# A change to a kernel

A Trainium2 kernel in raw Bass. Each change is traced through the code before it is run; then its result is given, and at the end why.

## The inputs

The reference program's inputs, by name, type and shape:

~~~text
x: float32 [2, 128, 512]
ctx_1024: float32 [2, 2048, 512]
mask_BxS2_bk0: bool [2, 2048]
L0_xattn_g1: float32 [512]
L0_xattn_b1: float32 [512]
L0_xattn_g2: float32 [512]
L0_xattn_b2: float32 [512]
L0_xattn_Wq: float32 [512, 1024]
L0_xattn_Wkv: float32 [512, 2048]
L0_xattn_Wout: float32 [1024, 512]
L0_attn_qw: float32 [512, 512]
L0_attn_kw: float32 [512, 512]
L0_attn_vw: float32 [512, 512]
L0_attn_ow: float32 [512, 512]
L0_ffn_Wg: float32 [512, 2048]
L0_ffn_bg: float32 [2048]
L0_ffn_Wu: float32 [512, 2048]
L0_ffn_bu: float32 [2048]
L0_ffn_Wd: float32 [2048, 512]
L0_ffn_bd: float32 [512]
L0_ffn_Wq: float32 [512, 512]
L0_ffn_keys: float32 [4, 64, 2, 64]
L0_ffn_down_embed: float32 [2048, 512]
L0_ffn_up_embed: float32 [2048, 512]
~~~

## The kernel

This version passes the check below. Parts that the changes do not touch are left out, as marked.

~~~python
from contextlib import ExitStack
import numpy as np
import concourse.bass as bass
from concourse import mybir
F32 = mybir.dt.float32
F32R = mybir.dt.float32r
U8 = mybir.dt.uint8
U32 = mybir.dt.uint32
ALU = mybir.AluOpType
ACT = mybir.ActivationFunctionType
AX = mybir.AxisListType
P = 128
EPS = 1e-5
HI, LO = 0, 1
def perceiver_layer(nc, x, ctx1024, mask, g1, b1, g2, b2, Wq, Wkv, Wout, qw, kw, vw, ow,
                    Wg, bg, Wu, bu, Wd, bd, fWq, keys, down, up, rope_cos, rope_sin, causal, select, out):
    B, L, D = x.shape
    N = ctx1024.shape[1]
    KD = D // P
    INNER = Wq.shape[1]
    DH = 64
    H = INNER // DH
    CW = 512
    NT = CW // P
    ROUNDS = N // CW
    HG = 4
# ... lines 27 to 29 left out
    XSC = DH ** -0.5
    SH, SD = 16, D // 16
    SSC = SD ** -0.5
    BIG = 1e30
    T2 = B * L
    F = Wg.shape[1]
    NEXP = down.shape[0]
    NK = 64
    RH = 4
    ETS = NEXP // P
    assert (B, L, D, N, F, NEXP) == (2, 128, 512, 2048, 2048, 2048)
    with ExitStack() as stack:
        def sb(name, shape, dt=F32):
            return stack.enter_context(nc.sbuf_tensor(name, shape, dt))
        def sem(name):
            return stack.enter_context(nc.semaphore(name))
        W = sb("W", [P, 16384], F32R)
        with nc.sbuf_tensor("QA", [P, 8192], F32R) as QA:
            pass
        with nc.sbuf_tensor("OTA", [P, 4096], F32R) as OTA:
            pass
        tail = sb("tail", [P, 4096])
        late = sb("late", [P, 4096])
        XA = sb("XA", [P, 8192], F32R)
        KV = sb("KV", [P, 8192], F32R)
        raw = sb("raw", [P, 2048])
        work = sb("work", [P, 2048])
        xst = sb("xst", [P, CW])
        PT = sb("PT", [P, 2, 2, CW], F32R)
        O = sb("O", [P, B, INNER])
        xres = sb("xres", [P, B, D])
# ... lines 61 to 66 stand in the diff
        rstd = sb("rstd", [P, 4])
        half = sb("half", [P, 4])
        mold = sb("mold", [P, B, H])
        mcur = sb("mcur", [P, 2, HG])
        negm = sb("negm", [P, 2, HG])
# ... lines 72 to 75 left out
        small = sb("small", [P, 64])
        pS = stack.enter_context(nc.psum_tensor("pS", [P, 2, 512], F32))
        pJ = stack.enter_context(nc.psum_tensor("pJ", [P, 2, 512], F32))
        pT = stack.enter_context(nc.psum_tensor("pT", [P, 2, 512], F32))
        pV = stack.enter_context(nc.psum_tensor("pV", [P, 512], F32))
        pX = stack.enter_context(nc.psum_tensor("pX", [P, 512], F32))
# ... lines 82 to 87 left out
        SP = work[:, 0:1024].rearrange("p (c n) -> p c n", c=2)
# ... lines 89 to 91 left out
        Of = O[:, :, :].rearrange("p b n -> p (b n)")
        Kg1, Kb1, Kg2, Kb2, Kbg, Kbu = 0, 4, 8, 12, 16, 32
        d_x = sem("d_x"); d_vec = sem("d_vec"); d_wq = sem("d_wq"); d_wkv = [sem("d_wkvA"), sem("d_wkvB")]
        d_raw = sem("d_raw"); d_mask = sem("d_mask")
        s_ident = sem("s_ident"); s_zero = sem("s_zero"); s_vt = sem("s_vt"); s_vec = sem("s_vec")
        s_wqh = sem("s_wqh"); s_wql = sem("s_wql"); s_wkvh = sem("s_wkvh"); s_wkvl = sem("s_wkvl")
        s_q = sem("s_q"); s_qh = sem("s_qh"); s_ql = sem("s_ql")
        s_stat = sem("s_stat"); s_rst = sem("s_rst"); s_lat = sem("s_lat"); s_latn = sem("s_latn"); s_bn = sem("s_bn"); s_ch = sem("s_chain")
        s_norm = sem("s_norm"); s_xtr = sem("s_xtr"); s_xh = sem("s_xh"); s_xT = sem("s_xT")
        s_mb = sem("s_mb")
        s_qk = sem("s_qk"); s_ttr = sem("s_ttr"); s_negm = sem("s_negm"); s_exp = sem("s_exp")
# ... lines 103 to 114 stand in the diff
        s_gu = sem("s_gu"); s_ge = sem("s_ge"); s_gur = sem("s_gur"); s_a = sem("s_a"); s_ah = sem("s_ah"); s_al = sem("s_al"); s_mo = sem("s_mo")
        s_dve2 = sem("s_dve2"); s_tk = sem("s_tk"); s_tke = sem("s_tke"); s_gn = sem("s_gn"); s_pl = sem("s_pl"); s_simc = sem("s_simc"); s_gt = sem("s_gt"); s_gh = sem("s_gh"); s_gl = sem("s_gl")
        s_selr = sem("s_selr"); s_iota = sem("s_iota")
        s_gd = sem("s_gd"); s_gexp = sem("s_gexp"); s_md = sem("s_md"); s_hs = sem("s_hs"); s_hs1 = sem("s_hs1"); s_dt = sem("s_dt"); s_dh = sem("s_dh"); s_dl = sem("s_dl")
        s_w = sem("s_w"); s_we = sem("s_we"); s_wr = sem("s_wr"); s_c = sem("s_c"); s_chi = sem("s_chi"); s_cl = sem("s_cl"); s_eo = sem("s_eo")
        s_ex = sem("s_ex"); s_exe = sem("s_exe"); s_fin = sem("s_fin")
        w4 = lambda w: w.rearrange("(k p) n -> p k n", p=P)
        blocks = [w4(Wout)[:, 0:4, :], w4(Wout)[:, 4:8, :], w4(qw), w4(kw), w4(vw), w4(ow), w4(fWq)]
# ... lines 123 to 128 left out
        FB = 7
        EB = FB + 12
        is_down = lambda n: n >= EB and (n - EB) % 2 == 0
        n_split = lambda n: sum(not is_down(m) for m in range(n))
        stage_of = lambda n: 0 if n < 2 else n if n < 4 else 1 - n % 2
        users = lambda n: [m for m in range(n) if stage_of(m) == stage_of(n)]
        staged = lambda n: (raw[:, :], work[:, :], late[:, 0:2048], late[:, 2048:4096])[stage_of(n)]
        slot_of = lambda n: 5 if n == 0 else (n - 1) % 4 if n < FB else (2, 3, 0, 4, 1)[(n - FB) % 5]
        slot = lambda n, part: (XA[:, 4096:8192] if slot_of(n) == 4 else XA[:, 0:4096] if slot_of(n) == 5 else W[:, 4096 * slot_of(n):4096 * slot_of(n) + 4096])[
# ... lines 138 to 148 left out
        def slot_free(eng, n):
            before = [m for m in range(n) if slot_of(m) == slot_of(n)]
            if before or slot_of(n) == 4:
                wait_used(eng, before[-1] if before else 5)
            elif n > 0:
                eng.wait_ge(s_proj, LAT + STEPS * ROUNDS)
            else:
                eng.wait_ge(s_proj, LAT + STEPS * ROUNDS - STEPS // 2)
        slot4 = lambda n, part: slot(n, part).rearrange("p (k n) -> p k n", k=4)
        def wait_staged(eng, n):
            eng.wait_ge(d_w[stage_of(n)], 16 * (len(users(n)) + 1))
        OT = OTA[:, :].rearrange("p (s c t) -> p s c t", s=2, c=8)
        HT = XA[:, 0:2048].rearrange("p (s c t) -> p s c t", s=2, c=4)
        QTs = XA[:, 2048:4096].rearrange("p (s c t) -> p s c t", s=2, c=4)
        AT = XA[:, 4096:6144].rearrange("p (s c t) -> p s c t", s=2, c=4)
        VV = XA[:, 6144:8192].rearrange("p (s b n) -> p s b n", s=2, b=B)
        KB = KV[:, :].rearrange("p (s c b h t) -> p s c b h t", s=2, c=4, b=B, h=4)
        rope = sb("rope", [P, 2, 16])
        cmask = sb("cmask", [P, P])
        QR = late[:, 0:1024].rearrange("p (b n) -> p b n", b=B)
        KR = late[:, 1024:2048].rearrange("p (b n) -> p b n", b=B)
        RTMP = late[:, 2048:3072].rearrange("p (i h e) -> p i h e", i=4, h=SH)
        SM = late[:, 3072:4096].rearrange("p (c n) -> p c n", c=2)
        hn = Of[:, 0:1024].rearrange("p (b n) -> p b n", b=B)
        an = Of[:, 1024:2048].rearrange("p (b n) -> p b n", b=B)
# ... lines 174 to 186 left out
        CM = late[:, 1536:1792]
        EXC = late[:, 1792:2048]
        EQ = late[:, 2048:4096]
        EW, MW = late[:, 2048:3072], late[:, 3072:4096]
# ... lines 191 to 196 stand in the diff
        WC = tail[:, 3072:3584].rearrange("p (c n) -> p c n", c=2)
        V8, IXF, VALS, EV, N8 = (tail[:, a:b] for a, b in ((3584, 3648), (3648, 3712), (3712, 3744), (3744, 3776), (3776, 3808)))
        ZS, OFF, EXB = tail[:, 3808:3812], tail[:, 3812:3816], tail[:, 3816:3818]
        IOTA, W8, GE = tail[:, 3818:3882], tail[:, 3882:3890], tail[:, 3890:3922]
        IX = sb("IX", [P, 64], U32)
# ... lines 202 to 225 left out
        def kv_copy(i, par, lat, s, op):
            src = pJ[:, i % 2, 0:T2 if lat else CW]
# ... lines 228 to 233 left out
        def _(sp):
# ... lines 235 to 273 left out
            for n in order:
                if n == FB + 2:
                    sp.wait_ge(s_pv2, 8)
                    sp.dma_start(EQ, select).then_inc(d_sel, 16)
                    for side in range(2):
                        sp.dma_start(xst[0:NK, 256 * side:256 * side + 256].rearrange("k (h n) -> k h n", h=RH),
                                     keys.rearrange("h k p n -> p k h n")[side]).then_inc(d_key, 16)
                if n == FB + 4:
                    sp.wait_ge(s_tt, 14)
                    sp.dma_start(hn[:, 0, :], bd.partition_broadcast(P)).then_inc(d_bd, 16)
                if n == 0:
                    sp.wait_ge(s_xtr, 4 * 2 * ROUNDS + 4)
                if n == 2:
# ... lines 287 to 298 stand in the diff
            sp.wait_ge(d_out, 16)
        @block.gpsimd
        def _(pool):
            gp = nc.gpsimd
            gp.memset(ident[:, :], 0.0).then_inc(s_ident, 1)
            gp.memset(half[:, :], -0.5).then_inc(s_zero, 1)
            gp.memset(QA[:, :].bitcast(U32), 0).then_inc(s_zero, 1)
# ... lines 306 to 315 left out
            def split_lo(n):
                pool.wait_ge(s_whi, n_split(n) + 1)
                gp.tensor_tensor(slot(n, LO), staged(n), slot(n, HI).bitcast(F32), ALU.subtract).then_inc(s_wlo, 1)
# ... lines 319 to 333 left out
            def unit(it, u, first):
# ... lines 335 to 347 left out
                else:
                    pool.wait_ge(s_alpha, U - UNITS + 1)
                    gp.tensor_tensor(lsum[:, b, hs], lsum[:, b, hs], alpha[:, par, :], ALU.mult).then_inc(s_lt, 1)
                    ov = O[:, b, 256 * g:256 * g + 256].rearrange("p (h e) -> p h e", h=HG)
# ... lines 352 to 354 left out
            def round_(it, first, last):
                for u in range(UNITS):
# ... lines 357 to 364 left out
                    unit(it, u, first)
                    if last and u == G:
                        split_lo(0)
            round_(0, True, False)
# ... lines 369 to 385 stand in the diff
            gp.iota(W8, [[-1, 8]], base=8, channel_multiplier=0, allow_small_or_imprecise_dtypes=True)
            gp.memset(delta[:, :], 0.0).then_inc(s_iota, 1)
            pool.wait_ge(s_iota, 1)
            gp.memset(delta[:, P - 1:P], 1.0).then_inc(s_iota, 1)
            split_lo(FB + 2)
            for ft in range(16):
# ... lines 392 to 399 stand in the diff
                if e >= 2:
                    pool.wait_ge(s_c, e - 1)
                gp.tensor_tensor(HS[:, e % 2, :], MW[:, 0:256], MW[:, 256:512], ALU.add).then_inc(s_hs, 1)
        @block.scalar
        def _(act):
# ... lines 405 to 410 stand in the diff
            def wkv_hi(k):
                act.wait_ge(d_wkv[k % 2], 16 * (k // 2 + 1))
                ac.activation(WKV[:, HI, k, :], (raw[:, :], Of)[k % 2], ACT.Copy).then_inc(s_wkvh, 1)
            def x_evac(e, k, c, n, kg, kb):
# ... lines 415 to 420 left out
            def split_hi(n, quarter=None):
                if not quarter:
                    wait_staged(act, n)
                    slot_free(act, n)
                cs = slice(0, 2048) if quarter is None else slice(512 * quarter, 512 * quarter + 512)
                ins = ac.activation(slot(n, HI)[:, cs], staged(n)[:, cs], ACT.Copy)
                if quarter in (None, 3):
                    ins.then_inc(s_whi, 1)
# ... lines 429 to 447 left out
            def round_(it, first, last):
# ... lines 449 to 460 left out
                for t in range(STEPS):
# ... lines 462 to 467 left out
                    ac.activation(SP[:, t % 2, 0:w], SP[:, t % 2, 0:w], ACT.Exp, bias=negm[:, par, i:i + 1],
                                  scale=XSC, accum_out=rs[:, par, i:i + 1]).then_inc(s_exp, 1)
# ... lines 470 to 485 left out
            round_(0, True, False)
            with act.Fori(1, ROUNDS) as it:
                round_(it, False, False)
            round_(ROUNDS, False, True)
# ... lines 490 to 560 stand in the diff
                if ft < 10 and j == 1:
                    act.wait_ge(s_tk, 3 * (ft // 5) + 1)
                    ac.activation(EV, EV, ACT.Exp).then_inc(s_tke, 1)
                if ft < 10 and j == 2:
                    act.wait_ge(s_tk, 3 * (ft // 5) + 2)
                    ac.activation(ZS, ZS, ACT.Ln).then_inc(s_tke, 1)
# ... lines 567 to 574 left out
            def front(e):
# ... lines 576 to 579 left out
                ac.activation(slot(n, HI)[:, 512 * (e % 4):512 * (e % 4) + 512], pS[:, 0, :], ACT.Copy).then_inc(s_dh, 1)
                act.wait_ge(s_gd, e + 1)
                if e >= 1:
                    act.wait_ge(s_md, e)
                ac.activation(EW, pJ[:, :, :].rearrange("p a n -> p (a n)"), ACT.Exp).then_inc(s_gexp, 1)
            front(0)
# ... lines 586 to 593 stand in the diff
                ac.activation(WE, pS[:, 1, 0:T2], ACT.Tanh, scale=0.5).then_inc(s_we, 1)
                act.wait_ge(s_c, e + 1)
                if e >= 2:
                    act.wait_ge(s_eo, e - 1)
                ac.activation(GT[:, e % 2, HI, :], WC[:, e % 2, :], ACT.Copy).then_inc(s_chi, 1)
        @block.vector
        def _(dve):
            ve = nc.vector
            links = [0]
            def link(ins):
                links[0] += 1
                ins.then_inc(s_ch, 1)
                dve.wait_ge(s_ch, links[0])
            def low(dst, src, hi):
                return ve.tensor_tensor(dst, src, hi.bitcast(F32), ALU.subtract)
# ... lines 609 to 624 left out
            for j in range(2):
                dve.wait_ge(s_wqh, j + 1)
                src = (raw[:, :].rearrange("p (k n) -> p k n", k=2), O[:, :, :])[j]
# ... lines 628 to 645 left out
            def round_(it, first, last):
# ... lines 647 to 662 left out
                for t in range(STEPS):
# ... lines 664 to 709 left out
                    if prep and t % 16 == 6:
                        dve.wait_ge(d_mask, 16 * r + 16)
                        passed(dve)
                        ve.tensor_scalar(MB[:, 1 - c, :], mraw[:, :], BIG, -BIG, ALU.mult, ALU.add).then_inc(s_mb, 1)
                pt_lo(STEPS - 1)
                add_output(UNITS - 1)
            round_(0, True, False)
            with dve.Fori(1, ROUNDS) as it:
# ... lines 718 to 819 stand in the diff
            for b in range(B):
                dve.wait_ge(s_sim, b + 1)
                ve.tensor_copy(SIM[:, b, :], pJ[:, b, :]).then_inc(s_simc, 1)
            dve.wait_ge(s_simc, 2)
            dve.wait_ge(d_bd, 16)
# ... lines 825 to 834 left out
            def top_sides(b):
                for s in range(2):
                    for h in range(RH):
                        col = 256 * s + NK * h
                        last = ve.max(V8v[:, s, h, :], SIM[:, b, col:col + NK])
                link(last)
                for s in range(2):
                    for h in range(RH):
                        col = 256 * s + NK * h
# ... lines 844 to 879 left out
            def place_y(b):
# ... lines 881 to 883 left out
                ve.tensor_scalar(RN[:, :, NK:P], RN[:, :, NK:P], -8.0, None, ALU.add).then_inc(s_gn, 1)
                ve.tensor_scalar(GE, IXFv[:, 0, :], float(NEXP // NK), None, ALU.is_ge)
                dve.wait_ge(s_tke, 3 * b + 3)
                link(ve.tensor_tensor(EXC, EXC, CM, ALU.mult))
                e8 = EXC.rearrange("p (n k) -> p n k", k=8)
                link(ve.tensor_tensor(e8, e8, GE.unsqueeze(2).broadcast_to([P, 32, 8]), ALU.mult))
                link(ve.tensor_reduce(EXB[:, b:b + 1], EXC, AX.X, ALU.add))
# ... lines 891 to 898 stand in the diff
                    (top_sides, top_sums, softmax_sum, place_x, place_y)[ft % 5](ft // 5)
                if ft in (6, 11):
                    b = ft // 11
                    dve.wait_ge(s_gh, b + 1)
                    low(GX[:, LO, :, b, :], pJ[:, b, :].rearrange("p (h t) -> p h t", h=RH), GX[:, HI, :, b, :]).then_inc(s_gl, 1)
# ... lines 904 to 909 left out
            def front(e):
                n = EB + 2 * (e // 4)
                cs = slice(512 * (e % 4), 512 * (e % 4) + 512)
# ... lines 913 to 920 left out
            for e in range(ETS):
# ... lines 922 to 924 left out
                link(ve.scalar_tensor_tensor(out=WR_, in0=WE, scalar=1.0, in1=pS[:, 1, 0:T2], op0=ALU.add, op1=ALU.mult))
                dve.wait_ge(s_hs, e + 1)
                if e == ETS - 1:
                    link(ve.tensor_tensor(HS[:, e % 2, :], HS[:, e % 2, :], EXT, ALU.add))
                ve.scalar_tensor_tensor(out=WC[:, e % 2, :], in0=WR_, scalar=0.5, in1=HS[:, e % 2, :],
# ... lines 930 to 935 stand in the diff
            last.then_inc(s_fin, 1)
        @block.tensor
        def _(pe):
            te = nc.tensor
            def product(dst, a, b, start, stop):
                te.matmul(dst, a(HI), b(HI), start=start, stop=False)
                te.matmul(dst, a(HI), b(LO), start=False, stop=False)
                return te.matmul(dst, a(LO), b(HI), start=False, stop=stop)
# ... lines 944 to 1043 left out
            round_(0, True, False)
            with pe.Fori(1, ROUNDS) as it:
                round_(it, False, False)
            round_(ROUNDS, False, True)
# ... lines 1048 to 1103 stand in the diff
                    last = product((pV, pX)[b][:, col:col + SD], lambda s: PT[:, n % 2, s, P * h:P * h + P],
                                   lambda s: VV[:, s, b, col:col + SD], True, True)
                last.then_inc(s_pv2, 1)
            pe.wait_ge(s_vl, 2)
            scores(0)
# ... lines 1109 to 1127 stand in the diff
                    last = product(pS[:, m // 2, T2 * (m % 2):T2 * (m % 2) + T2],
                                   lambda s: slot4(6, s)[:, k, P * m:P * m + P], lambda s: HT[:, s, k, :], k == 0, k == 3)
                if m % 2:
                    last.then_inc(s_q2, 1)
# ... lines 1132 to 1157 left out
            for ft in range(16):
# ... lines 1159 to 1172 left out
                if ft == 11:
                    pe.wait_ge(s_gl, 2)
                    pe.wait_ge(s_simc, 2)
                    for b in range(B):
                        last = te.transpose(pJ[0:1, 0, P * b:P * b + P], EXB[:, b:b + 1], ident[:, :])
                    last.then_inc(s_ex, 1)
                if ft == 12:
                    pe.wait_ge(s_exe, 1)
                    te.matmul(pJ[:, 1, 0:T2], delta[:, :], exrow[:, :], start=True, stop=True).then_inc(s_ex, 1)
# ... lines 1182 to 1193 stand in the diff
                    pe.wait_ge(s_md, e)
                for i in range(2):
                    te.matmul(pJ[:, i, :], SEL[:, e, :], GX[:, HI, 2 * i:2 * i + 2, :, :], start=True, stop=False)
                    te.matmul(pJ[:, i, :], SEL[:, e, :], GX[:, LO, 2 * i:2 * i + 2, :, :], start=False, stop=True)
                    last = te.matmul(pT[:, i, :], SEL[:, e, :], RT[:, 2 * i:2 * i + 2, :, :], start=True, stop=True)
                last.then_inc(s_gd, 1)
            def reach(e):
# ... lines 1201 to 1205 left out
                for k in range(4):
                    cs = slice(512 * j + P * k, 512 * j + P * k + P)
# ... lines 1208 to 1254 left out
~~~

## The check

Each version is built for the chip and then run in the instruction-level simulator with its race detector on. The run must end, and the outputs must be finite and agree with the reference within bounds. A version can fail by a data race, a semaphore race, a deadlock, NaN or inf, wrong values, a read of memory that it has not written, or a refusal by the build. The simulator fills memory that was never written with NaN and refuses most reads of bytes that still belong to an earlier tile.

## Change 1, to the kernel above

~~~diff
--- before.py
+++ after.py
@@ -61,6 +61,7 @@
         ident = sb("ident", [P, P])
         vrow = sb("vrow", [48, P])
         vec = sb("vec", [P, 48])
+        hbg = sb("hbg", [P, 16])
         mraw = sb("mraw", [P, CW], U8)
         st = sb("st", [P, 4, 6])
         mv = sb("mv", [P, 4, 2])
@@ -103,12 +104,12 @@
         s_proj = sem("s_proj"); s_kvh = sem("s_kvh"); s_kvl = sem("s_kvl")
         s_tr = sem("s_tr"); s_pth = sem("s_pth"); s_ptl = sem("s_ptl"); s_pv = sem("s_pv")
         s_dmt = sem("s_dmt"); s_dm = sem("s_dm"); s_alpha = sem("s_alpha"); s_lt = sem("s_lt"); s_osc = sem("s_osc"); s_ohalf = sem("s_ohalf"); s_oadd = sem("s_oadd")
-        d_w = [sem(f"d_w{i}") for i in range(4)]; d_key = sem("d_key"); d_rope = sem("d_rope"); d_sel = sem("d_sel"); d_out = sem("d_out"); d_bd = sem("d_bd")
+        d_w = [sem(f"d_w{i}") for i in range(4)]; d_key = sem("d_key"); d_rope = sem("d_rope"); d_sel = sem("d_sel"); d_out = sem("d_out"); d_bd = sem("d_bd"); d_down = sem("d_down"); s_eh = sem("s_eh"); s_el = sem("s_el")
         s_whi = sem("s_whi"); s_wlo = sem("s_wlo"); s_wuse = sem("s_wuse")
         s_src = sem("s_src")
         s_tt = sem("s_tt"); s_th = sem("s_th"); s_tl = sem("s_tl")
         s_dve = sem("s_dve"); s_ln = sem("s_ln"); s_pn = sem("s_pn")
-        s_yread = sem("s_yread")
+        s_y = sem("s_y"); s_qkv = sem("s_qkv"); s_mx = sem("s_mx")
         s_vh = sem("s_vh"); s_vl = sem("s_vl"); s_rope = sem("s_rope"); s_kz = sem("s_kz")
         s_sc = sem("s_sc"); s_sm = sem("s_sm"); s_se = sem("s_se"); s_pt2 = sem("s_pt2"); s_p2h = sem("s_p2h"); s_p2l = sem("s_p2l"); s_pv2 = sem("s_pv2")
         s_kt = sem("s_kt"); s_kh = sem("s_kh"); s_kl = sem("s_kl"); s_q2 = sem("s_q2"); s_q2h = sem("s_q2h"); s_q2l = sem("s_q2l"); s_sim = sem("s_sim")
@@ -191,6 +192,7 @@
         GN = tail[:, 0:512].rearrange("p (h n) -> p h n", h=RH)
         RN = tail[:, 512:1024].rearrange("p (h n) -> p h n", h=RH)
         ME = tail[:, 1024:1536].rearrange("p (c n) -> p c n", c=2)
+        MG, MS = tail[:, 2048:2560].rearrange("p (c n) -> p c n", c=2), tail[:, 2816:3072]
         MA = tail[:, 1536:2048].rearrange("p (c n) -> p c n", c=2)
         HS = tail[:, 2048:2560].rearrange("p (c n) -> p c n", c=2)
         WE, WR_ = tail[:, 2560:2816], tail[:, 2816:3072]
@@ -287,12 +289,20 @@
                     sp.wait_ge(s_qk, STEPS * (ROUNDS + 1))
                 if n == 4:
                     sp.wait_ge(s_tr, STEPS * (ROUNDS + 1))
-                if users(n):
-                    m = users(n)[-1]
-                    if is_down(m):
-                        sp.wait_ge(s_dt, 4 * ((m - EB) // 2 + 1))
-                    else:
-                        sp.wait_ge(s_wlo, n_split(m) + 1)
+                if is_down(n):
+                    q = (n - EB) // 2
+                    for j in range(2):
+                        if q == 0 and j == 0:
+                            sp.wait_ge(s_wlo, n_split(users(n)[-1]) + 1)
+                        elif q > 0:
+                            sp.wait_ge(s_dt, 4 * q - 2 + 2 * j)
+                        sp.dma_start(raw[:, 1024 * j:1024 * j + 1024].rearrange("p (k n) -> p k n", k=2),
+                                     blocks[n][:, 2 * j:2 * j + 2, :]).then_inc(d_down, 16)
+                    continue
+                if n > EB + 3:
+                    sp.wait_ge(s_el, n - EB - 3)
+                elif users(n):
+                    sp.wait_ge(s_wlo, n_split(users(n)[-1]) + 1)
                 sp.dma_start(staged(n).rearrange("p (k n) -> p k n", k=4), blocks[n]).then_inc(d_w[stage_of(n)], 16)
             sp.wait_ge(s_fin, 1)
             sp.dma_start(out.rearrange("b p d -> p b d"), an).then_inc(d_out, 16)
@@ -369,17 +379,19 @@
             with pool.Fori(1, ROUNDS) as it:
                 round_(it, False, False)
             round_(ROUNDS, False, True)
-            def row_rstd(i):
-                pool.wait_ge(s_ln, i + 1)
-                gp.tensor_scalar(rstd[:, 0:2], mv[:, 0:2, 1], EPS, None, ALU.add).then_inc(s_rst, 1)
-                pool.wait_ge(s_rst, 2 + 2 * ROUNDS + i + 1)
-                gp.tensor_tensor(rstd[:, 0:2], rstd[:, 0:2], half[:, 0:2], ALU.pow).then_inc(s_pn, 1)
+            def row_rstd(i, b):
+                pool.wait_ge(s_ln, 2 * i + b + 1)
+                gp.tensor_scalar(rstd[:, b:b + 1], mv[:, b:b + 1, 1], EPS, None, ALU.add).then_inc(s_rst, 1)
+                pool.wait_ge(s_rst, 2 + 2 * ROUNDS + 2 * i + b + 1)
+                gp.tensor_tensor(rstd[:, b:b + 1], rstd[:, b:b + 1], half[:, b:b + 1], ALU.pow).then_inc(s_pn, 1)
             for n in range(1, 4):
                 split_lo(n)
-            row_rstd(0)
+            for b in range(B):
+                row_rstd(0, b)
             for n in range(4, FB + 2):
                 split_lo(n)
-            row_rstd(1)
+            for b in range(B):
+                row_rstd(1, b)
             pool.wait_ge(s_pv2, 8)
             gp.memset(KV[:, 0:1024].bitcast(U32), 0).then_inc(s_kz, 1)
             gp.iota(IOTA, [[1, NK]], base=0, channel_multiplier=0, allow_small_or_imprecise_dtypes=True)
@@ -392,8 +404,6 @@
                 for n in tile_splits(ft):
                     split_lo(n)
             for e in range(ETS):
-                if e % 4 == 2 and e < ETS - 4:
-                    split_lo(EB + 2 * (e // 4) + 3)
                 pool.wait_ge(s_md, e + 1)
                 gp.tensor_tensor(MW[:, 0:512], MW[:, 0:512], MW[:, 512:1024], ALU.add).then_inc(s_hs1, 1)
                 pool.wait_ge(s_hs1, e + 1)
@@ -405,6 +415,8 @@
             ac = nc.scalar
             act.wait_ge(s_vt, 1)
             ac.activation(vec[:, :], pX[:, 0:48], ACT.Copy).then_inc(s_vec, 1)
+            act.wait_ge(s_vec, 1)
+            ac.mul(hbg[:, :], vec[:, Kbg:Kbg + 16], 0.5)
             act.wait_ge(d_wq, 32)
             ac.activation(WQ[:, HI, 0:2, :], raw[:, :].rearrange("p (k n) -> p k n", k=2), ACT.Copy).then_inc(s_wqh, 1)
             ac.activation(WQ[:, HI, 2:4, :], O[:, :, :], ACT.Copy).then_inc(s_wqh, 1)
@@ -490,71 +502,89 @@
             split_hi(1, 3)
             split_hi(2)
             nb = [0]
-            def transposed_hi(dst, n_banks):
-                for cc in range(n_banks):
-                    act.wait_ge(s_tt, nb[0] + 1)
-                    ac.activation(dst[:, HI, 2 * cc:2 * cc + 2, :], pT[:, nb[0] % 2, :].rearrange("p (c t) -> p c t", c=2),
-                                  ACT.Copy).then_inc(s_th, 1)
-                    nb[0] += 1
-            transposed_hi(OT, 4)
+            def transposed_hi(dst, b, c0=0):
+                act.wait_ge(s_tt, nb[0] + 1)
+                ac.activation(dst[:, HI, c0:c0 + 4, L * b:L * b + L], pT[:, nb[0] % 2, :].rearrange("p (c t) -> p c t", c=4),
+                              ACT.Copy).then_inc(s_th, 1)
+                nb[0] += 1
+            for b in range(B):
+                transposed_hi(OT, b)
+                transposed_hi(OT, b, 4)
             split_hi(3)
-            transposed_hi(HT, 2)
             split_hi(4)
-            split_hi(5)
-            split_hi(6)
-            act.wait_ge(s_wuse, 5)
-            for b in range(B):
+            def values_hi(b):
+                if b == 0:
+                    act.wait_ge(s_qkv, 3)
+                else:
+                    act.wait_ge(s_wuse, 5)
                 ac.activation(VV[:, HI, b, :], (pV, pX)[b][:, :], ACT.Copy).then_inc(s_vh, 1)
-            transposed_hi(QTs, 2)
-            split_hi(7)
-            act.wait_ge(s_kz, 1)
-            for cc in range(2):
+            def keys_hi(b):
                 act.wait_ge(s_tt, nb[0] + 1)
+                if b == 0:
+                    act.wait_ge(s_kz, 1)
                 for h in range(4):
                     rows = slice(SD * h, SD * h + SD)
-                    last = ac.activation(KB[rows, HI, 2 * cc:2 * cc + 2, :, h, :],
-                                         pT[rows, nb[0] % 2, :].rearrange("p (c b t) -> p c b t", c=2, b=B), ACT.Copy)
+                    last = ac.activation(KB[rows, HI, :, b, h, :], pT[rows, nb[0] % 2, :].rearrange("p (c t) -> p c t", c=4), ACT.Copy)
                 last.then_inc(s_th, 1)
                 nb[0] += 1
+            transposed_hi(HT, 0)
+            transposed_hi(HT, 1)
+            split_hi(5)
+            values_hi(0)
+            transposed_hi(QTs, 0)
+            keys_hi(0)
+            values_hi(1)
+            transposed_hi(QTs, 1)
+            keys_hi(1)
+            split_hi(6)
             def p_hi(n):
                 act.wait_ge(s_pt2, n + 1)
                 if n >= 2:
                     act.wait_ge(s_pv2, n - 1)
                 ac.activation(PT[:, n % 2, HI, :], pJ[:, n % 2, :], ACT.Copy).then_inc(s_p2h, 1)
             for n in range(8):
-                act.wait_ge(s_sm, n + 1)
-                ac.activation(SM[:, n % 2, :], SM[:, n % 2, :], ACT.Exp, scale=SSC).then_inc(s_se, 1)
+                act.wait_ge(s_mx, n + 1)
+                for i in range(4):
+                    last = ac.activation(SM[:, n % 2, P * i:P * i + P], SM[:, n % 2, P * i:P * i + P], ACT.Exp,
+                                         bias=negm[:, n % 2, i:i + 1], scale=SSC, accum_out=small[:, 4 * n + i:4 * n + i + 1])
+                last.then_inc(s_se, 1)
                 if n >= 1:
                     p_hi(n - 1)
                 if n == 3:
+                    split_hi(7)
+                if n == 5:
                     split_hi(8)
+                if n == 6:
+                    transposed_hi(AT, 0)
             p_hi(7)
-            transposed_hi(AT, 2)
-            transposed_hi(HT, 2)
+            transposed_hi(AT, 1)
+            transposed_hi(HT, 0)
             act.wait_ge(s_kt, 1)
             act.wait_ge(s_kz, 2)
-            kz = pV[:, 0:256].rearrange("p (m n) -> p m n", m=4)
+            kz = pJ[:, 1, 0:256].rearrange("p (m n) -> p m n", m=4)
             ac.activation(KBk[0:NK, HI, :, 0:NK], kz[0:NK], ACT.Copy)
             ac.activation(KBk[NK:P, HI, :, NK:P], kz[NK:P], ACT.Copy).then_inc(s_kh, 1)
+            transposed_hi(HT, 1)
             for j in range(2):
                 act.wait_ge(s_q2, j + 1)
                 ac.activation(QT2[:, HI, 2 * j:2 * j + 2, :], pS[:, j, :].rearrange("p (m t) -> p m t", m=2), ACT.Copy).then_inc(s_q2h, 1)
             act.wait_ge(d_sel, 16)
             ac.activation(KV[:, 1024:3072], EQ, ACT.Copy).then_inc(s_selr, 1)
             split_hi(FB + 2)
-            def gate_silu(ft):
+            def gate_tanh(ft):
                 act.wait_ge(s_gu, ft + 1)
                 if ft >= 2:
                     act.wait_ge(s_a, ft - 1)
-                ac.activation(ME[:, ft % 2, :], pS[:, ft % 2, 0:T2], ACT.Silu, bias=vec[:, Kbg + ft:Kbg + ft + 1]).then_inc(s_ge, 1)
-            gate_silu(0)
+                ac.activation(MG[:, ft % 2, :], pS[:, ft % 2, 0:T2], ACT.Identity, bias=hbg[:, ft:ft + 1], scale=0.5)
+                ac.activation(ME[:, ft % 2, :], pS[:, ft % 2, 0:T2], ACT.Tanh, bias=hbg[:, ft:ft + 1], scale=0.5).then_inc(s_ge, 1)
+            gate_tanh(0)
             for ft in range(16):
                 act.wait_ge(s_a, ft + 1)
                 if ft >= 2:
                     act.wait_ge(s_mo, ft - 1)
                 ac.activation(ACTT[:, ft % 2, HI, :], MA[:, ft % 2, :], ACT.Copy).then_inc(s_ah, 1)
                 if ft < 15:
-                    gate_silu(ft + 1)
+                    gate_tanh(ft + 1)
                 for n in tile_splits(ft):
                     split_hi(n)
                 j = ft % 5
@@ -586,8 +616,13 @@
             for e in range(ETS):
                 if e + 1 < ETS:
                     front(e + 1)
-                if e % 4 == 2 and e < ETS - 4:
-                    split_hi(EB + 2 * (e // 4) + 3)
+                if e % 4 >= 2 and e < ETS - 4:
+                    n, j = EB + 2 * (e // 4) + 3, e % 4 - 2
+                    if j == 0:
+                        wait_staged(act, n)
+                        slot_free(act, n)
+                    cs = slice(1024 * j, 1024 * j + 1024)
+                    ac.activation(slot(n, HI)[:, cs], staged(n)[:, cs], ACT.Copy).then_inc(s_eh, 1)
                 act.wait_ge(s_w, e + 1)
                 if e >= 1:
                     act.wait_ge(s_c, e)
@@ -718,102 +753,122 @@
                 round_(it, False, False)
             round_(ROUNDS, False, True)
             nb = [0]
-            def transposed_lo(dst, n_banks):
-                for cc in range(n_banks):
-                    dve.wait_ge(s_th, nb[0] + 1)
-                    low(dst[:, LO, 2 * cc:2 * cc + 2, :], pT[:, nb[0] % 2, :].rearrange("p (c t) -> p c t", c=2),
-                        dst[:, HI, 2 * cc:2 * cc + 2, :]).then_inc(s_tl, 1)
-                    nb[0] += 1
-            def add_rows(i):
-                dve.wait_ge(s_wuse, (2, 6)[i])
-                for b in range(B):
-                    last = ve.tensor_tensor(xres[:, b, :], pS[:, b, :], xres[:, b, :], ALU.add)
-                last.then_inc(s_yread, 1)
-                dve.wait_ge(s_yread, i + 1)
-                for b in range(B):
-                    last = ve.bn_stats(st[:, b, :], xres[:, b, :])
-                link(last)
-                for b in range(B):
-                    last = ve.bn_aggr(mv[:, b, :], st[:, b, :])
-                last.then_inc(s_ln, 1)
-                dve.wait_ge(s_ln, i + 1)
-                dve.wait_ge(s_pn, i + 1)
-                for b in range(B):
-                    last = ve.tensor_scalar(hn[:, b, :], xres[:, b, :], mv[:, b, 0:1], rstd[:, b:b + 1], ALU.subtract, ALU.mult)
-                last.then_inc(s_src, 1)
+            def transposed_lo(dst, b, c0=0):
+                dve.wait_ge(s_th, nb[0] + 1)
+                hi = dst[:, HI, c0:c0 + 4, L * b:L * b + L]
+                low(dst[:, LO, c0:c0 + 4, L * b:L * b + L], pT[:, nb[0] % 2, :].rearrange("p (c t) -> p c t", c=4), hi).then_inc(s_tl, 1)
+                nb[0] += 1
+            def add_rows(i, b):
+                if b == 0:
+                    dve.wait_ge(s_y, i + 1)
+                else:
+                    dve.wait_ge(s_wuse, (2, 6)[i])
+                y = (pS[:, b, :], (pV, pX)[b][:, :])[i]
+                link(ve.tensor_tensor(xres[:, b, :], y, xres[:, b, :], ALU.add))
+                link(ve.bn_stats(st[:, b, :], xres[:, b, :]))
+                ve.bn_aggr(mv[:, b, :], st[:, b, :]).then_inc(s_ln, 1)
+            def norm_rows(i, b):
+                dve.wait_ge(s_ln, 2 * i + b + 1)
+                dve.wait_ge(s_pn, 2 * i + b + 1)
+                ve.tensor_scalar(hn[:, b, :], xres[:, b, :], mv[:, b, 0:1], rstd[:, b:b + 1], ALU.subtract, ALU.mult).then_inc(s_src, 1)
             dve.wait_ge(s_osc, UNITS * (ROUNDS + 1))
             dve.wait_ge(s_oadd, UNITS * (ROUNDS + 1))
             link(ve.reciprocal(small[:, 0:32], lsum[:, :, :].rearrange("p b h -> p (b h)")))
-            ov = Of.rearrange("p (h e) -> p h e", e=DH)
-            ve.tensor_tensor(ov, ov, small[:, 0:32].unsqueeze(2).broadcast_to([P, B * H, DH]), ALU.mult).then_inc(s_src, 1)
-            transposed_lo(OT, 4)
+            for b in range(B):
+                ov = O[:, b, :].rearrange("p (h e) -> p h e", e=DH)
+                ve.tensor_tensor(ov, ov, small[:, H * b:H * b + H].unsqueeze(2).broadcast_to([P, H, DH]), ALU.mult).then_inc(s_src, 1)
+            for b in range(B):
+                transposed_lo(OT, b)
+                transposed_lo(OT, b, 4)
             dve.wait_ge(s_pv, STEPS * (ROUNDS + 1))
             ve.memset(KV[:, :].bitcast(U32), 0).then_inc(s_kz, 1)
-            add_rows(0)
-            transposed_lo(HT, 2)
+            add_rows(0, 0)
+            norm_rows(0, 0)
+            add_rows(0, 1)
+            transposed_lo(HT, 0)
+            norm_rows(0, 1)
             dve.wait_ge(d_rope, 48)
             dve.wait_ge(s_wlo, 4)
-            for m, (bank, R) in enumerate(((pS, QR), (pJ, KR))):
-                dve.wait_ge(s_wuse, m + 3)
-                for b in range(B):
-                    z = bank[:, b, :].rearrange("p (h e two) -> p h e two", h=SH, two=2)
-                    r = R[:, b, :].rearrange("p (h e two) -> p h e two", h=SH, two=2)
-                    cos = rope[:, 0, :].unsqueeze(1).broadcast_to([P, SH, SD // 2])
-                    sin = rope[:, 1, :].unsqueeze(1).broadcast_to([P, SH, SD // 2])
-                    ve.tensor_tensor(RTMP[:, 0], z[:, :, :, 0], cos, ALU.mult)
-                    ve.tensor_tensor(RTMP[:, 1], z[:, :, :, 1], sin, ALU.mult)
-                    ve.tensor_tensor(RTMP[:, 2], z[:, :, :, 0], sin, ALU.mult)
-                    link(ve.tensor_tensor(RTMP[:, 3], z[:, :, :, 1], cos, ALU.mult))
-                    ve.tensor_tensor(r[:, :, :, 0], RTMP[:, 0], RTMP[:, 1], ALU.subtract)
-                    ve.tensor_tensor(r[:, :, :, 1], RTMP[:, 2], RTMP[:, 3], ALU.add).then_inc(s_rope, 1)
-                    dve.wait_ge(s_rope, 2 * m + b + 1)
-            for b in range(B):
+            def rotate(m, b):
+                if b == 0:
+                    dve.wait_ge(s_qkv, m + 1)
+                else:
+                    dve.wait_ge(s_wuse, m + 3)
+                z = (pS, pJ)[m][:, b, :].rearrange("p (h e two) -> p h e two", h=SH, two=2)
+                r = (QR, KR)[m][:, b, :].rearrange("p (h e two) -> p h e two", h=SH, two=2)
+                cos = rope[:, 0, :].unsqueeze(1).broadcast_to([P, SH, SD // 2])
+                sin = rope[:, 1, :].unsqueeze(1).broadcast_to([P, SH, SD // 2])
+                ve.tensor_tensor(RTMP[:, 0], z[:, :, :, 0], cos, ALU.mult)
+                ve.tensor_tensor(RTMP[:, 1], z[:, :, :, 1], sin, ALU.mult)
+                ve.tensor_tensor(RTMP[:, 2], z[:, :, :, 0], sin, ALU.mult)
+                link(ve.tensor_tensor(RTMP[:, 3], z[:, :, :, 1], cos, ALU.mult))
+                ve.tensor_tensor(r[:, :, :, 0], RTMP[:, 0], RTMP[:, 1], ALU.subtract)
+                ve.tensor_tensor(r[:, :, :, 1], RTMP[:, 2], RTMP[:, 3], ALU.add).then_inc(s_rope, 1)
+                dve.wait_ge(s_rope, 2 * b + m + 1)
+            def values_lo(b):
                 dve.wait_ge(s_vh, b + 1)
                 low(VV[:, LO, b, :], (pV, pX)[b][:, :], VV[:, HI, b, :]).then_inc(s_vl, 1)
-            transposed_lo(QTs, 2)
-            for cc in range(2):
+            def keys_lo(b):
                 dve.wait_ge(s_th, nb[0] + 1)
                 for h in range(4):
                     rows = slice(SD * h, SD * h + SD)
-                    last = low(KB[rows, LO, 2 * cc:2 * cc + 2, :, h, :],
-                               pT[rows, nb[0] % 2, :].rearrange("p (c b t) -> p c b t", c=2, b=B),
-                               KB[rows, HI, 2 * cc:2 * cc + 2, :, h, :])
+                    last = low(KB[rows, LO, :, b, h, :], pT[rows, nb[0] % 2, :].rearrange("p (c t) -> p c t", c=4),
+                               KB[rows, HI, :, b, h, :])
                 last.then_inc(s_tl, 1)
                 nb[0] += 1
-            def p_lo(n):
-                dve.wait_ge(s_se, n + 1)
-                b, c = n // 4, n % 4
-                ve.tensor_reduce(small[:, 16 * b + 4 * c:16 * b + 4 * c + 4], SM[:, n % 2, :].rearrange("p (h t) -> p h t", h=4),
-                                 AX.X, ALU.add)
-                dve.wait_ge(s_p2h, n + 1)
-                low(PT[:, n % 2, LO, :], pJ[:, n % 2, :], PT[:, n % 2, HI, :]).then_inc(s_p2l, 1)
-            for n in range(8):
-                sm = SM[:, n % 2, :].rearrange("p (h t) -> p h t", h=4)
+            rotate(0, 0)
+            transposed_lo(HT, 1)
+            rotate(1, 0)
+            values_lo(0)
+            transposed_lo(QTs, 0)
+            keys_lo(0)
+            rotate(0, 1)
+            rotate(1, 1)
+            values_lo(1)
+            transposed_lo(QTs, 1)
+            keys_lo(1)
+            def row_max(n):
                 dve.wait_ge(s_sc, n + 1)
                 if n >= 2:
                     dve.wait_ge(s_pt2, n - 1)
-                link(ve.tensor_tensor(sm, pS[:, n % 2, :].rearrange("p (h t) -> p h t", h=4),
-                                      cmask[:, :].unsqueeze(1).broadcast_to([P, 4, P]), ALU.add))
-                link(ve.tensor_reduce(small[:, 32:36], sm, AX.X, ALU.max))
-                ve.tensor_tensor(sm, sm, small[:, 32:36].unsqueeze(2).broadcast_to([P, 4, P]), ALU.subtract).then_inc(s_sm, 1)
+                for i in range(4):
+                    last = ve.tensor_tensor_reduce(out=SM[:, n % 2, P * i:P * i + P], in0=pS[:, n % 2, P * i:P * i + P],
+                                                   in1=cmask[:, :], scale=1.0, scalar=-3e38, op0=ALU.add, op1=ALU.max,
+                                                   accum_out=mcur[:, n % 2, i:i + 1])
+                last.then_inc(s_sm, 1)
+                dve.wait_ge(s_sm, n + 1)
+                ve.tensor_scalar(negm[:, n % 2, :], mcur[:, n % 2, :], -SSC, None, ALU.mult).then_inc(s_mx, 1)
+            def p_lo(n):
+                dve.wait_ge(s_p2h, n + 1)
+                low(PT[:, n % 2, LO, :], pJ[:, n % 2, :], PT[:, n % 2, HI, :]).then_inc(s_p2l, 1)
+            def norm_heads(b):
+                dve.wait_ge(s_se, 4 * b + 4)
+                link(ve.reciprocal(small[:, 32 + 16 * b:48 + 16 * b], small[:, 16 * b:16 * b + 16]))
+                dve.wait_ge(s_pv2, 4 * b + 4)
+                ve.tensor_tensor(an[:, b, :].rearrange("p (h e) -> p h e", e=SD),
+                                 (pV, pX)[b][:, :].rearrange("p (h e) -> p h e", e=SD),
+                                 small[:, 32 + 16 * b:48 + 16 * b].unsqueeze(2).broadcast_to([P, SH, SD]), ALU.mult).then_inc(s_src, 1)
+            for n in range(8):
+                row_max(n)
                 if n >= 1:
                     p_lo(n - 1)
+                if n == 5:
+                    norm_heads(0)
+                if n == 6:
+                    transposed_lo(AT, 0)
             p_lo(7)
-            dve.wait_ge(s_p2l, 8)
-            link(ve.reciprocal(small[:, 0:32], small[:, 0:32]))
-            dve.wait_ge(s_pv2, 8)
-            for b in range(B):
-                last = ve.tensor_tensor(an[:, b, :].rearrange("p (h e) -> p h e", e=SD),
-                                        (pV, pX)[b][:, :].rearrange("p (h e) -> p h e", e=SD),
-                                        small[:, 16 * b:16 * b + 16].unsqueeze(2).broadcast_to([P, SH, SD]), ALU.mult)
-            last.then_inc(s_src, 1)
-            transposed_lo(AT, 2)
-            add_rows(1)
-            transposed_lo(HT, 2)
+            norm_heads(1)
+            add_rows(1, 0)
+            transposed_lo(AT, 1)
+            norm_rows(1, 0)
+            add_rows(1, 1)
+            transposed_lo(HT, 0)
+            norm_rows(1, 1)
             dve.wait_ge(s_kh, 1)
-            kz = pV[:, 0:256].rearrange("p (m n) -> p m n", m=4)
+            kz = pJ[:, 1, 0:256].rearrange("p (m n) -> p m n", m=4)
             low(KBk[0:NK, LO, :, 0:NK], kz[0:NK], KBk[0:NK, HI, :, 0:NK])
             low(KBk[NK:P, LO, :, NK:P], kz[NK:P], KBk[NK:P, HI, :, NK:P]).then_inc(s_kl, 1)
+            transposed_lo(HT, 1)
             for j in range(2):
                 dve.wait_ge(s_q2h, j + 1)
                 low(QT2[:, LO, 2 * j:2 * j + 2, :], pS[:, j, :].rearrange("p (m t) -> p m t", m=2), QT2[:, HI, 2 * j:2 * j + 2, :]).then_inc(s_q2l, 1)
@@ -891,8 +946,10 @@
             dve.wait_ge(s_iota, 2)
             for ft in range(16):
                 dve.wait_ge(s_ge, ft + 1)
+                link(ve.scalar_tensor_tensor(out=MS, in0=ME[:, ft % 2, :], scalar=1.0, in1=MG[:, ft % 2, :],
+                                             op0=ALU.add, op1=ALU.mult))
                 ve.scalar_tensor_tensor(out=MA[:, ft % 2, :], in0=pS[:, ft % 2, T2:2 * T2], scalar=vec[:, Kbu + ft:Kbu + ft + 1],
-                                        in1=ME[:, ft % 2, :], op0=ALU.add, op1=ALU.mult).then_inc(s_a, 1)
+                                        in1=MS, op0=ALU.add, op1=ALU.mult).then_inc(s_a, 1)
                 dve.wait_ge(s_ah, ft + 1)
                 low(ACTT[:, ft % 2, LO, :], MA[:, ft % 2, :], ACTT[:, ft % 2, HI, :]).then_inc(s_al, 1)
                 if ft < 10:
@@ -930,6 +987,11 @@
                                         op0=ALU.mult, op1=ALU.mult).then_inc(s_c, 1)
                 dve.wait_ge(s_chi, e + 1)
                 low(GT[:, e % 2, LO, :], WC[:, e % 2, :], GT[:, e % 2, HI, :]).then_inc(s_cl, 1)
+                if e % 4 >= 2 and e < ETS - 4:
+                    n, j = EB + 2 * (e // 4) + 3, e % 4 - 2
+                    cs = slice(1024 * j, 1024 * j + 1024)
+                    dve.wait_ge(s_eh, 2 * (e // 4) + j + 1)
+                    low(slot(n, LO)[:, cs], staged(n)[:, cs], slot(n, HI)[:, cs]).then_inc(s_el, 1)
             dve.wait_ge(s_eo, ETS)
             for b in range(B):
                 last = ve.tensor_tensor(an[:, b, :], (pV, pX)[b][:, :], an[:, b, :], ALU.add)
@@ -1048,56 +1110,70 @@
             pe.wait_ge(s_ptl, STEPS * (ROUNDS + 1))
             pe.wait_ge(s_oadd, UNITS * (ROUNDS + 1))
             nb = [0]
-            def transpose_rows(src, n_banks, ready):
-                pe.wait_ge(s_src, ready)
-                for cc in range(n_banks):
-                    if nb[0] >= 2:
-                        pe.wait_ge(s_tl, nb[0] - 1)
-                    for ci in range(2):
-                        for b in range(B):
-                            col = P * (2 * cc + ci)
-                            last = te.transpose(pT[:, nb[0] % 2, P * (2 * ci + b):P * (2 * ci + b) + P],
-                                                src[:, b, col:col + P], ident[:, :])
-                    last.then_inc(s_tt, 1)
-                    nb[0] += 1
+            def transpose_rows(src, b, ready, count, c0=0):
+                pe.wait_ge(ready, count)
+                if nb[0] >= 2:
+                    pe.wait_ge(s_tl, nb[0] - 1)
+                for c in range(4):
+                    last = te.transpose(pT[:, nb[0] % 2, P * c:P * c + P], src[:, b, P * (c0 + c):P * (c0 + c) + P], ident[:, :])
+                last.then_inc(s_tt, 1)
+                nb[0] += 1
             def weight_ready(n):
-                pe.wait_ge(s_wlo, n_split(n) + 1)
-            def rows(dst, src, n, k0=0, start=True, stop=True):
-                for b in range(B):
-                    for k in range(4):
-                        last = product(dst(b), lambda s: src[:, s, k0 + k, L * b:L * b + L], lambda s: slot4(n, s)[:, k, :],
-                                       start and k == 0, stop and k == 3)
-                return last.then_inc(s_wuse, 1)
-            transpose_rows(O, 4, 1)
-            pe.wait_ge(s_tl, 4)
-            weight_ready(0)
-            rows(lambda b: pS[:, b, :], OT, 0, 0, True, False)
-            weight_ready(1)
-            rows(lambda b: pS[:, b, :], OT, 1, 4, False, True)
-            transpose_rows(hn, 2, 2)
+                if n > EB + 1:
+                    pe.wait_ge(s_el, n - EB - 1)
+                else:
+                    pe.wait_ge(s_wlo, n_split(n) + 1)
+            def rows(dst, src, b, n, k0=0, start=True, stop=True):
+                for k in range(4):
+                    last = product(dst, lambda s: src[:, s, k0 + k, L * b:L * b + L], lambda s: slot4(n, s)[:, k, :],
+                                   start and k == 0, stop and k == 3)
+                return last
+            for b in range(B):
+                transpose_rows(O, b, s_src, b + 1)
+                transpose_rows(O, b, s_src, b + 1, 4)
+            for b in range(B):
+                pe.wait_ge(s_tl, 2 * b + 2)
+                for n in range(2):
+                    weight_ready(n)
+                    last = rows(pS[:, b, :], OT, b, n, 4 * n, n == 0, n == 1)
+                    if b == 1:
+                        last.then_inc(s_wuse, 1)
+                    elif n == 1:
+                        last.then_inc(s_y, 1)
+            def project_rows(m, b):
+                weight_ready(2 + m)
+                rows((pS[:, b, :], pJ[:, b, :], (pV, pX)[b][:, :])[m], HT, b, 2 + m).then_inc(s_wuse if b == 1 else s_qkv, 1)
+            transpose_rows(hn, 0, s_src, 3)
+            pe.wait_ge(s_tl, 5)
+            project_rows(0, 0)
+            transpose_rows(hn, 1, s_src, 4)
+            project_rows(1, 0)
+            project_rows(2, 0)
+            transpose_rows(QR, 0, s_rope, 1)
             pe.wait_ge(s_tl, 6)
-            for m, dst in enumerate((lambda b: pS[:, b, :], lambda b: pJ[:, b, :], lambda b: (pV, pX)[b][:, :])):
-                weight_ready(2 + m)
-                rows(dst, HT, 2 + m)
-            pe.wait_ge(s_rope, 2)
-            transpose_rows(QR, 2, 2)
-            pe.wait_ge(s_rope, 4)
-            transpose_rows(KR, 2, 2)
-            pe.wait_ge(s_tl, 10)
+            project_rows(0, 1)
+            transpose_rows(KR, 0, s_rope, 2)
+            project_rows(1, 1)
+            project_rows(2, 1)
+            transpose_rows(QR, 1, s_rope, 3)
+            transpose_rows(KR, 1, s_rope, 4)
             def scores(n):
                 b, c = n // 4, n % 4
+                if c == 0:
+                    pe.wait_ge(s_tl, 8 + 2 * b)
                 if n >= 2:
                     pe.wait_ge(s_sm, n - 1)
                 product(pS[:, n % 2, :], lambda s: QTs[:, s, c, L * b:L * b + L],
                         lambda s: KB[:, s, c, b, :, :], True, True).then_inc(s_sc, 1)
-            def probs_values(n):
-                b, c = n // 4, n % 4
+            def transpose_probs(n):
                 pe.wait_ge(s_se, n + 1)
                 if n >= 2:
                     pe.wait_ge(s_p2l, n - 1)
                 for h in range(4):
                     last = te.transpose(pJ[:, n % 2, P * h:P * h + P], SM[:, n % 2, P * h:P * h + P], ident[:, :])
                 last.then_inc(s_pt2, 1)
+            def probs_values(n):
+                b, c = n // 4, n % 4
                 pe.wait_ge(s_p2l, n + 1)
                 for h in range(4):
                     col = SD * (4 * c + h)
@@ -1109,19 +1185,26 @@
             for n in range(8):
                 if n + 1 < 8:
                     scores(n + 1)
-                probs_values(n)
-            transpose_rows(an, 2, 3)
+                transpose_probs(n)
+                if n >= 1:
+                    probs_values(n - 1)
+                if n == 5:
+                    transpose_rows(an, 0, s_src, 5)
+                if n == 6:
+                    pe.wait_ge(s_tl, 11)
+                    weight_ready(5)
+                    rows(pV[:, :], AT, 0, 5).then_inc(s_y, 1)
+            probs_values(7)
+            transpose_rows(an, 1, s_src, 6)
             pe.wait_ge(s_tl, 12)
-            pe.wait_ge(s_sm, 8)
-            weight_ready(5)
-            rows(lambda b: pS[:, b, :], AT, 5)
-            transpose_rows(hn, 2, 4)
+            rows(pX[:, :], AT, 1, 5).then_inc(s_wuse, 1)
+            transpose_rows(hn, 0, s_src, 7)
             pe.wait_ge(d_key, 32)
             for m in range(4):
-                last = te.transpose(pV[:, NK * m:NK * m + NK], xst[0:NK, P * m:P * m + P], ident[0:NK, 0:NK])
+                last = te.transpose(pJ[:, 1, NK * m:NK * m + NK], xst[0:NK, P * m:P * m + P], ident[0:NK, 0:NK])
             last.then_inc(s_kt, 1)
+            transpose_rows(hn, 1, s_src, 8)
             pe.wait_ge(s_tl, 14)
-            pe.wait_ge(s_yread, 2)
             weight_ready(6)
             for m in range(4):
                 for k in range(4):
@@ -1182,12 +1265,12 @@
             def front(e):
                 q, j = e // 4, e % 4
                 n = EB + 2 * q
-                if j == 0:
-                    wait_staged(pe, n)
+                if j % 2 == 0:
+                    pe.wait_ge(d_down, 16 * (e // 2 + 1))
                 if e >= 1:
                     pe.wait_ge(s_dl, e)
                 for k in range(4):
-                    last = te.transpose(pS[:, 0, P * k:P * k + P], staged(n)[:, 512 * j + P * k:512 * j + P * k + P], ident[:, :])
+                    last = te.transpose(pS[:, 0, P * k:P * k + P], raw[:, 512 * j + P * k:512 * j + P * k + P], ident[:, :])
                 last.then_inc(s_dt, 1)
                 if e >= 1:
                     pe.wait_ge(s_gexp, e)
~~~

### Trace

1. The diff by hunk.
 - A new SBUF tensor `hbg` [P,16], and new semaphores d_down, s_eh, s_el, s_y, s_qkv, s_mx. s_yread goes.
 - Views `MG` = tail[2048:2560] and `MS` = tail[2816:3072].
 - sp: down blocks arrive in two halves of `raw` on `d_down`; later up blocks wait on `s_el`.
 - Pool: rstd per batch row, and no split inside the expert loop.
 - Scalar: hbg, transposes per batch, values/keys per b, Exp with bias and accum_out, Silu replaced by Tanh, half splits with s_eh.
 - Vector: the matching low parts, row_max, norm_heads, MS, and half splits with s_el.
 - PE: per-b transposes and rows, pipelined probabilities, keys through pJ[:,1], and fronts reading `raw` behind d_down.

2. Space and hbg. Growth is 64 bytes; the total cannot be formed from the printed lines. `ac.mul(hbg...)` follows a wait on s_vec 1. It reads vec[16:32], inside 48 columns. Its first reader is gate_tanh(0), behind many later Scalar increments and waits such as s_tt to s_th to s_tl to s_gu. Closed.

3. Is the gate still right? z/2 is in MG and tanh(z/2) in ME, so (ME+1)*MG = z*sigmoid(z). MG shares bytes with HS and MS with WR_. HS is first written by Pool after s_md 1, which follows the ft loop on Vector. MG for tile ft is rewritten only after s_a ft-1, that is, once tile ft-2 has been consumed. The `link` orders MS before MA. Other uses of these tail columns in the left-out lines cannot be seen.

4. s_tl and s_tt order. All three engines run OT b0, b0, b1, b1 (1-4), HT0 5, HT1 6, QTs0 7, KB0 8, QTs1 9, KB1 10, AT0 11, AT1 12, HT0 13, HT1 14. PE waits 2 and 4 for OT, 5, 6, `8 + 2 * b` for scores, then 11, 12, 14. Every count fits, and sp's `s_tt, 14` still means all of hn has been transposed.

5. s_wuse. Only b == 1 increments it: blocks 0..4 give 1..5 and block 5 gives 6, as before. s_y reaches 1 (rows b0) and 2 (AT b0); s_qkv reaches 3. s_src runs O 1,2; norm 3,4; heads 5,6; norm 7,8. PE's ready values match.

6. Can PE overwrite a bank still being read? project_rows(0,0) writes pS[:,0] after s_src 3, which follows the add. project_rows(0,1) writes pS[:,1] after s_src 4. scores(1) writes pS[:,1] after s_rope 3, and probabilities into pJ[:,1] come after s_rope 4. rows(pV, AT) comes after s_src 5, when norm_heads(0) has read pV. Key transposes into pJ[:,1] come after `s_p2l` 8, waited for in probs_values(7). Is the removed `s_sm, 8` missed before q2 writes pS? transpose_probs(7) waited for s_se 8, which lies behind s_mx 8 and thus s_sm 8. Closed.

7. HT at XA[0:2048] overlaps slot 5, block 0. HT0 is written after s_tt 5, a transpose behind both b rows of block 0 on PE. The Trainium skill's tensor engine page has MATMULs start and complete in program order, so those reads are over.

8. Row statistics. s_ln and s_pn run 1..4 as 2i+b+1; s_rst has base 2+2*ROUNDS plus 2i+b+1. Pool's row_rstd(0,1) comes before split_lo(4), and it needs only s_ln 2, behind s_wuse 2. No cycle. row_rstd(1,0) follows split_lo(8), whose high part Scalar does at n == 5.

9. Attention loop. n=0: row_max gives s_sm 1 and s_mx 1, Exp gives s_se 1, transpose_probs gives s_pt2 1. n=1: Exp, then p_hi(0), p_lo(0), probs_values(0). n=5: norm_heads(0) needs s_pv2 4, made by probs_values(3) in PE's n=4. n=6: AT0 needs s_tt 11 from PE's n=5. n=7: p_hi(6), then p_hi(7) outside. No cycle. The accumulated sums at 4n+i equal 16b+4c+i, and the reciprocals fill 32..63 of 64. negm[n%2] is rewritten after s_pt2 n-1, behind the Exp of n-2. One Vector input is in PSUM and one in SBUF, which is legal.

10. Up blocks. e=2,3 split block 22, e=6,7 block 24, e=10,11 block 26. s_el becomes 2, 4, 6. sp waits 2 before 24 and 4 before 26; weight_ready(22) waits 2 and (24) 4. s_eh values 2*(e//4)+j+1 give 1..6. These fit.

11. Down blocks: is each half protected against overwriting? For q=1, j=0 waits s_dt 2 and j=1 waits s_dt 4; the halves were read by e=0,1 and e=2,3. q=3 waits 10 and 12. Right. In q=0 the first half waits for block 17's low split, covering all of raw.

12. Does PE's wait identify its half? The lines are `sp.dma_start(raw[:, 1024 * j:...]...).then_inc(d_down, 16)` for j = 0 and 1, and `pe.wait_ge(d_down, 16 * (e // 2 + 1))`. At q=0 the condition is `if q == 0 and j == 0` with `elif q > 0`, so j=1 has no wait at all: both DMAs are in flight on the one semaphore. PE at e=0 waits for 16. The DMA page of the Trainium skill says that completion is not FIFO per issuing engine, and that two in-flight DMAs sharing a semaphore can let an intermediate wait pass before the first has landed. So, unless PE is already ordered behind both loads by then, 16 may come from the second half, or from parts of both, while PE reads raw[:,0:512] of the first.

13. Is that cured later? For q=1, j=0 is issued after s_dt 2 and j=1 after s_dt 4; PE at e=4 waits for 48 and nothing makes sp wait for the j=0 completion first. Both can again be in flight. Other visible multi-DMA semaphores are waited for in full: d_key 32, d_rope 48, d_wq 32. d_wkv is two semaphores, and each d_w stage load waits for the previous consumer. d_down is the only printed one waited for at an intermediate count with a second increment unordered. The unseen `order` list cannot put a wait between the two halves, as both are issued inside one trip.

14. Weighing. Buffer, bank and counter walks closed everywhere else that is printed. The d_down waits for 48 and likely for 16 can be met by either of two unordered increments, on every schedule. A detector reports this as a wait that different increments can meet. The same fault leaves raw exposed to an early read, but it lies in the semaphore first. A pass remains possible only if the checker takes DMAs of one queue to complete in order. The forecast is a semaphore race on d_down.

Verdict before the run: it fails with a semaphore race (chance of passing: 17 in 100).

### Result

The version failed with a semaphore race.

~~~text
SemaphoreRace: PE (I-9069) waits for semaphore $156 d_down >= 48, which can be met by SP (I-177) (incremented it to 48) and also by SP (I-179) (incremented it to 64): on hardware the wait may pass after either.
~~~

## Trying a fix

Step 13 found it: PE's wait for 48 is `front(4)`; SP's I-177 and I-179, which reach 48 and 64, are the two halves of q = 1. The unguarded second half of step 12 likewise shares the semaphore, though the message does not name the wait for 16. Each half needs its own semaphore, which leaves both in flight.

~~~diff
--- before.py
+++ after.py
@@ -105,5 +105,5 @@
         s_tr = sem("s_tr"); s_pth = sem("s_pth"); s_ptl = sem("s_ptl"); s_pv = sem("s_pv")
         s_dmt = sem("s_dmt"); s_dm = sem("s_dm"); s_alpha = sem("s_alpha"); s_lt = sem("s_lt"); s_osc = sem("s_osc"); s_ohalf = sem("s_ohalf"); s_oadd = sem("s_oadd")
-        d_w = [sem(f"d_w{i}") for i in range(4)]; d_key = sem("d_key"); d_rope = sem("d_rope"); d_sel = sem("d_sel"); d_out = sem("d_out"); d_bd = sem("d_bd"); d_down = sem("d_down"); s_eh = sem("s_eh"); s_el = sem("s_el")
+        d_w = [sem(f"d_w{i}") for i in range(4)]; d_key = sem("d_key"); d_rope = sem("d_rope"); d_sel = sem("d_sel"); d_out = sem("d_out"); d_bd = sem("d_bd"); d_down = [sem("d_downA"), sem("d_downB")]; s_eh = sem("s_eh"); s_el = sem("s_el")
         s_whi = sem("s_whi"); s_wlo = sem("s_wlo"); s_wuse = sem("s_wuse")
         s_src = sem("s_src")
@@ -298,5 +298,5 @@
                             sp.wait_ge(s_dt, 4 * q - 2 + 2 * j)
                         sp.dma_start(raw[:, 1024 * j:1024 * j + 1024].rearrange("p (k n) -> p k n", k=2),
-                                     blocks[n][:, 2 * j:2 * j + 2, :]).then_inc(d_down, 16)
+                                     blocks[n][:, 2 * j:2 * j + 2, :]).then_inc(d_down[j], 16)
                     continue
                 if n > EB + 3:
@@ -1267,5 +1267,5 @@
                 n = EB + 2 * q
                 if j % 2 == 0:
-                    pe.wait_ge(d_down, 16 * (e // 2 + 1))
+                    pe.wait_ge(d_down[j // 2], 16 * (q + 1))
                 if e >= 1:
                     pe.wait_ge(s_dl, e)
~~~

Each semaphore now has one load in flight. The load of q + 1 in half 0 waits for `s_dt` 4q + 2, and that in half 1 for 4q + 4, both behind PE's wait on the earlier load. Counts run 16 to 64 on each. One semaphore more should fit. The remaining risk is a second race hidden by this one, most likely where `MG` and `MS` share columns or in left-out lines. Chance of passing: 79 in 100.

The patched version passed the check.

The pass confirms that one semaphore per half removes the report and that one semaphore more fits; the patched version was not run on a chip. The patch cures the fault and gives up no overlap. "Each half needs its own semaphore" is too strong: a wait by sp for each half before it issues the next, in the next block too, would also order them on one semaphore, at the cost of that overlap. The second race feared around `MG` and `MS` did not show.

## Why change 1 failed

The rule is in the Trainium skill's DMA page: completion is not FIFO per issuing engine, and two DMAs in flight on one semaphore can fill a count together. Before the change a down block came in one load, waited for in full by `wait_staged(pe, n)`, and the next load into `raw` waited for the last of its four `s_dt` increments. So one load was in flight on that semaphore. By the DMA page a chip could be harmed: PE could transpose bytes of `raw` that have not landed (not run).

The trace in hindsight. The forecast was right. Step 13 decided it, and it holds.

Step 14 rests on a guess where it expects a report on the wait for 16 on every schedule: the message does not show why that wait was not named. The wait for 64 at e = 6 has the same weakness as that for 48: the load of q = 2, j = 0 waits only for `s_dt` 6, from `front(5)`. The patched version removes this as well.

Recounted and sound are `s_tt` 14, `s_el` 2, 4, 6 and `s_dt` 10 and 12 for q = 3. The patched version's pass shows no second fault in the simulator from what steps 2 to 11 walked.

To carry over. When one DMA load is cut into halves with separate waits, check whether the second half can be issued before the first has landed. If so, a partial count on a shared semaphore does not identify the half: give each its own, or make the issuer wait between them.
